# A change to a kernel

A Trainium2 kernel in raw Bass. Each change is traced through the code before it is run; then its result is given, and at the end why.

## The inputs

From the reference program:

~~~python
kernel_name = 'mk_seq_preln_d1_jaxref_r4_48b1ac'
~~~

The reference program's inputs, by name, type and shape:

~~~text
L0_attn_q_x: float32 [16, 512, 256]
L0_attn_ln1_w: float32 [256]
L0_attn_ln1_b: float32 [256]
L0_attn_wq: float32 [256, 256]
L0_attn_bq: float32 [256]
L0_attn_wk: float32 [256, 256]
L0_attn_bk: float32 [256]
L0_attn_wv: float32 [256, 256]
L0_attn_bv: float32 [256]
L0_attn_wo: float32 [256, 256]
L0_attn_bo: float32 [256]
L0_attn_ln2_w: float32 [256]
L0_attn_ln2_b: float32 [256]
L0_attn_fc_w: float32 [256, 1024]
L0_attn_fc_b: float32 [1024]
L0_attn_proj_w: float32 [1024, 256]
L0_attn_proj_b: float32 [256]
L0_ffn_gate_w: float32 [8, 256]
L0_ffn_w_up: float32 [8, 768, 256]
L0_ffn_w_down: float32 [8, 256, 384]
L0_ffn_sg_gate: float32 [384, 256]
L0_ffn_sg_up: float32 [384, 256]
L0_ffn_sg_down: float32 [256, 384]
~~~

## The kernel

This version passes the check below. Parts that the changes do not touch are left out, as marked.

~~~python
from contextlib import ExitStack
import concourse.bass as bass
from concourse import mybir
FP32 = mybir.dt.float32
BF16 = mybir.dt.bfloat16
INT32 = mybir.dt.int32
UINT32 = mybir.dt.uint32
ALU = mybir.AluOpType
ACT = mybir.ActivationFunctionType
AX = mybir.AxisListType
P = 128
TOKENS = 16 * 512
D = 256
KC = D // P
HEADS = 16
HD = D // HEADS
MLP = 4 * D
FCH = MLP // P
EXPERTS = 8
HALF = 384
HCH = HALF // P
TPB = 4
BLOCK = TPB * P
BLOCKS = TOKENS // BLOCK
EPS = 1e-5
SUB = 2
TILE = SUB * P
REGION = TOKENS + TILE
SORTED_TILES = 2 * TOKENS // TILE + EXPERTS - 1
SPARE_TILES = EXPERTS
ROW = D + 4
C_TOK, C_W0, C_W1, C_E0 = D, D + 1, D + 2, D + 3
EXU = KC * 2 * HALF
EXW = EXU + HCH * D
POOL_TILE = 3
SPLIT = 2
POOL_HEADS = 6
RANKS_AT = 5
ORDER = (POOL_TILE, 0, 1, 2)
POOL_STEPS = 14
HH = HEADS * HD
def build(nc, x, wqkv, b_tok, ln1w, ln1b, ln2w, ln2b, wo, fc_w, fc_b, proj_w, gate_w, sg_up, sg_down,
          experts, out):
    ctx = ExitStack()
    with ctx:
        def sb(name, shape, dt=FP32):
            return ctx.enter_context(nc.sbuf_tensor(name, shape, dt))
        def sem(name):
            return ctx.enter_context(nc.semaphore(name))
        x_blk = x.rearrange("(b t p) d -> b p t d", t=TPB, p=P)
        out_blk = out[0:TOKENS, :].rearrange("(b t p) d -> b p t d", t=TPB, p=P)
        rows_sorted = nc.dram_tensor("rows_sorted", [EXPERTS * REGION + SPARE_TILES * TILE, ROW], FP32,
# ... lines 53 to 74 left out
        prod = sb("prod", [P, HEADS * HH])
# ... lines 76 to 125 left out
        def carver(buffer):
            used = [0]
            def piece(n):
                used[0] += n
                assert used[0] <= buffer.shape[1]
                return buffer[:, used[0] - n:used[0]]
            return piece
# ... lines 133 to 153 left out
        def bank(name):
            return ctx.enter_context(nc.psum_tensor(name, [P, 512], FP32))
        p_xT, p_q0, p_q1, p_v, p_b0, p_b1, p_b2, p_b3 = (
            bank(n) for n in ("p_xT", "p_q0", "p_q1", "p_v", "p_b0", "p_b1", "p_b2", "p_b3"))
        p_qk = (p_q0, p_q1)
        def small(j):
            used = [D]
            def piece(n):
                used[0] += n
                assert used[0] <= 2 * D
                return p_qk[j][:, used[0] - n:used[0]]
            return (piece(2 * TPB).rearrange("p (t s) -> p t s", s=2),
                    piece(2 * TPB).rearrange("p (t s) -> p t s", s=2),
                    piece(3 * HEADS))
        _, mv_b, _ = small(1)
        den = [small(j)[2] for j in range(2)]
        tail_0, tail_1 = (b[:, D + 64:2 * D] for b in p_qk)
        neg_top = tail_1[:, 0:TPB]
        first2 = tail_1[:, 32:32 + 2 * TPB].rearrange("p (s t) -> p s t", s=2)
        rank = tail_0[:, 48:48 + TPB * EXPERTS].rearrange("p (t e) -> p t e", t=TPB)
        gap_1 = tail_0[:, 80:80 + TPB]
        shared_bank = (p_b2, p_b3, p_b0, p_b2, p_b3, p_b2)
        shared_last = (p_b2, p_b3) * HCH
        p_route = p_xT[:, D:2 * D]
        LOGITS, RANKS = 0, 2 * TPB * EXPERTS
        gu_banks, y_bank = ((p_q0, p_q1, p_v), (p_b0, p_b1, p_b2)), p_b3
        weights_in = [sem(f"weights_in{j}") for j in range(3)]
        experts_in = sem("experts_in")
        pool_const = sem("pool_const")
        const_ready = sem("const_ready")
        tmp_ready = sem("tmp_ready")
        bias_ready = sem("bias_ready")
        xin_loaded = sem("xin_loaded")
        ln1_sum = sem("ln1_sum")
# ... lines 188 to 223 left out
        x1_read = sem("x1_read")
# ... lines 225 to 230 left out
        rows_ready = sem("rows_ready")
# ... lines 232 to 243 left out
        up_psum = sem("up_psum")
        up_taken = sem("up_taken")
# ... lines 246 to 255 left out
        tables_ready = sem("tables_ready")
# ... lines 257 to 268 left out
        def wait(eng, s, value):
            if not isinstance(value, int) or value > 0:
                eng.wait_ge(s, value)
        def stand_alone(eng):
            eng.sem_inc(waits_passed, 1)
        class Chain:
            def __init__(self, eng, s):
                self.eng, self.s, self.base, self.n = eng, s, 0, 0
            def __call__(self, ins):
                self.later(ins)
                self.sync()
            def later(self, ins):
                self.n += 1
                ins.then_inc(self.s, 1)
                return self.n
            def reached(self, n):
                self.eng.wait_ge(self.s, self.base + n)
            def sync(self):
                self.eng.wait_ge(self.s, self.base + self.n)
            def enter(self, done, per_round):
                self.before, self.per_round = self.base + self.n, per_round
                self.base, self.n = self.before + done * per_round, 0
            def leave(self, rounds):
                assert self.n == self.per_round, f"{self.n} steps in a round"
                self.base, self.n = self.before + rounds * self.per_round, 0
        def announce(eng, ins, s, value):
            ins.then_inc(s, 1)
            eng.wait_ge(s, value)
        FIRST, PAIRS = 4, (BLOCKS - 6) // 2
        def periods(eng, body, chain=None, steps=0):
            for c in range(FIRST):
                body(c, c)
            with eng.Fori(0, PAIRS) as m:
                if chain:
                    chain.enter(m, steps)
                body(2 * m + FIRST, 0)
                body(2 * m + FIRST + 1, 1)
                if chain:
                    chain.leave(PAIRS)
            for c in range(FIRST + 2 * PAIRS, BLOCKS + 3):
                body(c, c)
        def stages(c):
            return (not isinstance(c, int) or c < BLOCKS, not isinstance(c, int) or c < BLOCKS - 1,
                    *(not isinstance(c, int) or s <= c < BLOCKS + s for s in (1, 2, 3)))
        block = ctx.enter_context(nc.Block())
        @block.sync
        def _(sp):
            sp.dma_start(xin[:], x_blk[0]).then_inc(xin_loaded, 16)
            for dst, src in ((wqkv_sb, wqkv), (ln_sb[:, 0, :], ln1w), (ln_sb[:, 1, :], ln1b),
                             (ln_sb[:, 2, :], ln2w), (ln_sb[:, 3, :], ln2b), (fcb_sb, fc_b)):
                sp.dma_start(dst[:] if dst in (wqkv_sb, fcb_sb) else dst, src).then_inc(weights_in[0], 16)
            sp.dma_start(prod[:, 0:5 * D], b_tok.to_broadcast([P, 5 * D])).then_inc(weights_in[0], 16)
            for dst, src in ((wo_sb, wo), (fc_sb, fc_w), (proj_sb, proj_w)):
                sp.dma_start(dst[:], src).then_inc(weights_in[1], 16)
# ... lines 323 to 331 left out
            def body(c, j):
                core, more, stage_b, stage_c, stage_d = stages(c)
                if stage_b:
                    wait(sp, x1_read, 2 * (c - 1))
                    sp.dma_start(xres[:], x_blk[bass.ds(c - 1, 1)].rearrange("b p t d -> p (b t) d")
                                 ).then_inc(xres_loaded, 16)
# ... lines 338 to 341 left out
                if isinstance(c, int) and c in (1, 2):
                    for e in range((c - 1) * EXPERTS // 2, c * EXPERTS // 2):
                        sp.dma_start(exp_dn[:, e, :], experts[e, :, EXU:EXW]).then_inc(experts_in, 16)
                if stage_d and (core or stage_b):
                    store(c, j)
            def store(c, j):
                wait(sp, out_ready, c - 2)
                sp.dma_start(out_blk[bass.ds(c - 3, 1)].rearrange("b p t d -> p (b t) d"), x1[(j + 1) % 2][:]
                             ).then_inc(out_stored, 16)
            periods(sp, body)
            def load(k, j):
                row = sp.value_load(tab_row[0:1, bass.ds(k, 1)], min_val=0,
                                    max_val=EXPERTS * REGION + (SPARE_TILES - 1) * TILE)
                wait(sp, gT_psum, k - 1)
                wait(sp, xg_meta, k - 1)
                sp.dma_start(xg[j], rows_sorted[bass.ds(row, TILE), :].rearrange("(a p) r -> p a r", p=P)
                             ).then_inc(xg_loaded[j], 16)
            def load_up(k, j):
                e = sp.value_load(tab_ei[0:1, bass.ds(k, 1)], min_val=0, max_val=EXPERTS - 1)
                wait(sp, gu_psum, HCH * (k - 1))
                sp.dma_start(exp_up[j][:], experts[bass.ds(e, 1), :, 0:EXU].rearrange("a p n -> p (a n)")
                             ).then_inc(up_loaded[j], 16)
            sp.wait_ge(tables_ready, 1)
            load_up(0, 0)
            load_up(1, 1)
            sp.wait_ge(pads_at, 1)
            sp.wait_ge(init_stored, 48)
            for e in range(EXPERTS):
                row = sp.value_load(pad_at[0:1, e:e + 1], min_val=0, max_val=EXPERTS * REGION - TILE)
                sp.dma_start(rows_sorted[bass.ds(row, TILE), :],
                             rows_sorted[EXPERTS * REGION:EXPERTS * REGION + TILE, :]).then_inc(pads_stored, 16)
            sp.wait_ge(pads_stored, 16 * EXPERTS)
            sp.wait_ge(scattered, 16 * 2 * TPB * BLOCKS)
            load(0, 0)
            load(1, 1)
            store(BLOCKS + 1, BLOCKS + 1)
            store(BLOCKS + 2, BLOCKS + 2)
            with sp.Fori(1, SORTED_TILES // 2) as m:
                load(2 * m, 0)
                load_up(2 * m, 0)
                load(2 * m + 1, 1)
                load_up(2 * m + 1, 1)
            load(SORTED_TILES - 1, 0)
            load_up(SORTED_TILES - 1, 0)
            sp.wait_ge(out_stored, 16 * BLOCKS)
            for j in range(2):
                sp.wait_ge(added[j], 16 * SORTED_TILES)
        @block.gpsimd
        def _(pool):
# ... lines 391 to 398 left out
            g.iota(iota_e[:], [[1, EXPERTS]], base=0, channel_multiplier=0,
                   allow_small_or_imprecise_dtypes=True).then_inc(pool_const, 1)
            g.iota(iota_r[:], [[REGION, EXPERTS]], base=0, channel_multiplier=0,
                   allow_small_or_imprecise_dtypes=True).then_inc(pool_const, 1)
            g.iota(tok[:], [[P, TPB]], base=-BLOCK, channel_multiplier=1,
                   allow_small_or_imprecise_dtypes=True).then_inc(pool_const, 1)
            g.iota(iota_p[:], [[0, 1]], base=0, channel_multiplier=1,
                   allow_small_or_imprecise_dtypes=True).then_inc(pool_const, 1)
            def halve_once(at, w, n):
                done(g.tensor_tensor(prod_pool[:, at:at + n * w], prod_pool[:, at:at + n * w],
                                     prod_pool[:, at + n * w:at + 2 * n * w], ALU.add))
            def halve(dst, at=0, first=8):
                w = dst.shape[-1]
                n = first
                while n > 1:
                    halve_once(at, w, n)
                    n //= 2
                return g.tensor_tensor(dst, prod_pool[:, at:at + w], prod_pool[:, at + w:at + 2 * w], ALU.add)
            def scores(q, k, n):
                return g.tensor_tensor(
                    prod_pool[:, 0:n * HH].rearrange("p (d h g) -> p d h g", d=HD, g=HEADS),
                    q.rearrange("p (h d) -> p d h", d=HD).unsqueeze(3).to_broadcast([P, HD, n, HEADS]),
                    k.unsqueeze(2).to_broadcast([P, HD, n, HEADS]), ALU.mult)
            def mixed(sc, v, n):
                return g.tensor_tensor(
                    prod_pool[:, 0:n * HH].rearrange("p (g h e) -> p g h e", g=HEADS, e=HD),
                    sc.rearrange("p h g -> p g h").unsqueeze(3).to_broadcast([P, HEADS, n, HD]),
                    v.unsqueeze(2).to_broadcast([P, HEADS, n, HD]), ALU.mult)
            def flat(z):
                return z.rearrange("p h e -> p (h e)")
            def by_head(k):
                return k.rearrange("p (g d) -> p d g", d=HD)
            def heads(c):
                wait(pool, feat_ready, 4 * c + SPLIT + 1)
                own = slice(HEADS, HEADS + POOL_HEADS)
                features = eqk[SPLIT % 2]
                announce(pool, scores(features[:, (HEADS - POOL_HEADS) * HD:D], by_head(features[:, D:2 * D]), POOL_HEADS),
                         share_qk_used, c + 1)
                announce(pool, halve(flat(s_pool[:, own, :])), pool_s, c + 1)
                announce(pool, mixed(s_pool[:, own, :], v_dve[SPLIT % 2][:].rearrange("p e g -> p g e"),
                                     POOL_HEADS), share_v_used, c + 1)
                announce(pool, halve(flat(qkv_pool[:, own, :])), pool_qkv, c + 1)
            def scatter(c, j):
                wait(pool, tok_written, c - 1)
                wait(pool, slots_ready, c - 1)
                stand_alone(pool)
                for s in range(2):
                    for t in range(TPB):
                        pool.indirect_dma_start(
                            out=rows_sorted[:, :],
                            out_offset=bass.IndirectOffsetOnAxis(
                                ap=slot[:, s * TPB + t:s * TPB + t + 1], axis=0),
                            in_=rows[j % 2][:, t, :], in_offset=None).then_inc(scattered, 16)
            def gate_shared(c):
                wait(pool, up_taken, 2 * HCH * (c - 2))
                announce(pool, g.tensor_tensor(sg_g[:], sg_g[:], sg_u[:], ALU.mult), shared_h, c - 2)
            def body(c, j):
# ... lines 456 to 477 left out
                if isinstance(c, int) and c == BLOCKS:
                    g.iota(iota_k, [[1, SORTED_TILES]], base=0, channel_multiplier=0,
                           allow_small_or_imprecise_dtypes=True).then_inc(pool_const, 1)
                    g.iota(iota_w, [[16, SORTED_TILES + 1]], base=0, channel_multiplier=0,
                           allow_small_or_imprecise_dtypes=True).then_inc(pool_const, 1)
            periods(pool, body, done, 2 * POOL_STEPS)
            pool.wait_ge(out_stored, 16 * BLOCKS)
            pool.wait_ge(init_stored, 48)
            pool.wait_ge(tables_ready, 1)
            def add(k, j):
                if isinstance(k, int):
# ... lines 489 to 508 left out
        def _(act):
            a = nc.scalar
            def take_x(c, u):
                n = 4 * c + u
                wait(act, xT_psum, n + 1)
                wait(act, qkv_psum, n - 1)
                for k in range(KC):
                    ins = a.activation(xnT[u % 2][:, k, :], p_xT[:, k * P:(k + 1) * P], ACT.Identity,
                                       bias=ln_sb[:, 1, k:k + 1], scale=ln_sb[:, 0, k:k + 1])
                ins.then_inc(xnT_ready, 1)
            def take_qkv(c, u):
                n = 4 * c + u
                wait(act, qkv_psum, n + 1)
                wait(act, feat_ready, n - 1)
                if u == 0:
                    wait(act, share_qk_used, c)
                a.activation(eqk[u % 2][:], p_qk[u % 2][:], ACT.Exp, bias=neg_1[:, 0:1])
                if u == 0:
                    wait(act, pool_v_used, c)
                    ins = a.activation(v_pool[:],
                                       p_v[:, 0:D].rearrange("p (e h) -> p h e", h=HEADS), ACT.Copy)
                else:
                    wait(act, pq_free, n - 1)
                    if u == SPLIT:
                        wait(act, share_v_used, c)
                    ins = a.activation(v_dve[u % 2][:].rearrange("p e h -> p (e h)"), p_v[:, 0:D], ACT.Copy)
                ins.then_inc(qkv_taken, 1)
            def norm(dst, src, scales, ready):
                for t in range(TPB):
                    a.activation(dst(t), src(t), ACT.Identity, bias=scales[:, 1, t:t + 1],
                                 scale=scales[:, 0, t:t + 1]).then_inc(ready, 1)
# ... lines 540 to 554 left out
            def ln1_scales(b):
                act.wait_ge(ln1_var, TPB * (b + 1))
                a.activation(sq_a[:, 0, :], square_a[:], ACT.Ln, bias=eps_1[:, 0:1], scale=1.0 / D).then_inc(ln1_log, 1)
                a.activation(sq_a[:, 1, :], square_a[:], ACT.Ln, bias=eps_2[:, 0:1], scale=(1.0 + EPS) / D
                             ).then_inc(ln1_log, 1)
                act.wait_ge(ln1_log, 2 * (b + 1))
                wait(act, scale_ready, b)
                a.activation(rs_a[:, 0:2], sq_a[:], ACT.Exp, scale=-0.5).then_inc(ln1_std, 1)
                act.wait_ge(ln1_std, b + 1)
                for t in range(TPB):
                    a.activation(rs_a[:, 2:4, t], rs_a[:, 0:2, t], ACT.Copy, scale=mean_a[:, t:t + 1]
                                 ).then_inc(ln1_scale, 1)
            def keep_scales(c):
                act.wait_ge(ln1_scale, TPB * (c + 1))
                wait(act, a_ready, TPB * c)
                a.activation(a_scale[:], rs_a[:, 0:4:2], ACT.Copy).then_inc(scale_ready, 1)
            def norm_1(b):
                wait(act, ln1_scale, TPB * (b + 1))
                norm(lambda t: xin[:, t, :], lambda t: xin[:, t, :], rs_a[:, 1:4:2], xhat_ready)
            def take_pair(dst, n, banks, psum, ready):
                for k, bnk in enumerate(banks):
                    wait(act, psum, KC * (n - 1) + k + 1)
                    a.activation(dst[:, k, :], bnk[:], ACT.Copy).then_inc(ready, 1)
            def take_shared(c, parts):
                wait(act, down_psum, c - 2)
                banks = shared_bank if stages(c)[2] else shared_last
                for n in parts:
                    wait(act, up_psum, 2 * HCH * (c - 2) + n + 1)
                    dst, func = ((sg_g, ACT.Silu), (sg_u, ACT.Copy))[n % 2]
                    a.activation(dst[:, n // 2, :], banks[n][:], func).then_inc(up_taken, 1)
            def rsqrt(out, var, log, std, n):
                a.activation(var, var, ACT.Ln).then_inc(log, 1)
                act.wait_ge(log, n)
                a.activation(out, var, ACT.Exp, scale=-0.5).then_inc(std, 1)
            def table(func, at=1):
                a.activation(act_tmp[:, at:at + 1], act_tmp[:, 0:1], func)
            def table_exp_ln():
                a.preload_act_table_set("natural_log_exp_and_others")
            def ln3_scales(c, j, k):
                tiles = range(TPB // 2 * k, TPB // 2 * (k + 1))
                half, n = slice(tiles[0], tiles[-1] + 1), 2 * (c - 1) + k + 1
                wait(act, x1_read, n)
                for t in tiles:
                    a.activation(act_junk[:, t, :], x1[(j + 1) % 2][:, t, :], ACT.Copy, accum_out=sum_c[:, t:t + 1]
                                 ).then_inc(ln3_sum, 1)
                act.wait_ge(ln3_sum, TPB // 2 * n)
                a.activation(mean_c[:, half], sum_c[:, half], ACT.Copy, scale=-1.0 / D).then_inc(ln3_mean, 1)
                act.wait_ge(ln3_mean, n)
                for t in tiles:
                    a.activation(act_junk[:, t, :], x1[(j + 1) % 2][:, t, :], ACT.Square, bias=mean_c[:, t:t + 1],
                                 accum_out=square_c[:, t:t + 1]).then_inc(ln3_var, 1)
                act.wait_ge(ln3_var, TPB // 2 * n)
                a.activation(sq_c[:, half], square_c[:, half], ACT.Ln, bias=eps_1[:, 0:1], scale=1.0 / D
                             ).then_inc(ln3_log, 1)
                act.wait_ge(ln3_log, n)
                wait(act, rows_ready, TPB * (c - 1))
                a.activation(rs_c[:, 0, half], sq_c[:, half], ACT.Exp, scale=-0.5).then_inc(ln3_std, 1)
                act.wait_ge(ln3_std, n)
                for t in tiles:
                    a.activation(rs_c[:, 1, t:t + 1], rs_c[:, 0, t:t + 1], ACT.Copy, scale=mean_c[:, t:t + 1]
                                 ).then_inc(ln3_scale, 1)
            def normed_rows(n, j):
                wait(act, ln3_scale, TPB * n)
                if isinstance(n, int) and n == 1:
                    act.wait_ge(init_stored, 48)
                wait(act, scattered, 16 * 2 * TPB * (n - 2))
                norm(lambda t: rows[j % 2][:, t, 0:D], lambda t: x1[j % 2][:, t, :], rs_c, rows_ready)
            def token_numbers(c, j):
                a.activation(tok[:], tok[:], ACT.Identity, bias=block_1[:, 0:1]).then_inc(tok_moved, 1)
                act.wait_ge(tok_moved, c - 1)
                a.activation(rows[j % 2][:, :, C_TOK], tok[:], ACT.Copy).then_inc(tok_written, 1)
            def body(c, j):
# ... lines 627 to 657 left out
                if stage_b:
# ... lines 659 to 663 left out
                    for f in range(FCH):
                        wait(act, fc_psum, FCH * (c - 1) + f + 1)
                        a.activation(hid[:, f, :], (p_b2, p_b3)[f % 2][:], ACT.Gelu,
                                     bias=fcb_sb[:, f:f + 1]).then_inc(gelu_ready, 1)
                        if more:
                            ln1_sums(c + 1, f)
                table_exp_ln()
                if stage_c:
                    wait(act, gap_ready, c - 1)
                    a.activation(gap_e[:], gap[:], ACT.Exp).then_inc(gap_exp, 1)
                if core:
                    take_qkv(c, 3)
                if more:
                    ln1_scales(c + 1)
                    norm_1(c + 1)
                    take_x(c + 1, 0)
                    take_x(c + 1, 1)
                    take_qkv(c + 1, 0)
                if stage_b:
                    ln3_scales(c, j, 0)
                    ln3_scales(c, j, 1)
                if more:
                    take_qkv(c + 1, 1)
                if stage_c:
                    table(ACT.Silu)
                    take_shared(c, range(2))
                    if stage_b and not core:
                        normed_rows(c, j + 1)
                    take_shared(c, range(2, 4))
                if more:
                    take_x(c + 1, 2)
                if stage_c:
                    take_shared(c, range(4, 2 * HCH))
            act.wait_ge(pool_const, 3)
            act.wait_ge(tmp_ready, 1)
            table_exp_ln()
            for i in range(2 * TPB):
                ln1_sums(0, i)
            ln1_scales(0)
            norm_1(0)
            act.wait_ge(weights_in[0], 16 * 7)
            take_x(0, 0)
            take_x(0, 1)
            take_qkv(0, 0)
            take_qkv(0, 1)
            take_x(0, 2)
            periods(act, body)
            def take_gT(k, j):
                act.wait_ge(gT_psum, k + 1)
                wait(act, gu_psum, HCH * (k - 1))
                a.activation(xgT[j], p_xT[:], ACT.Copy).then_inc(gT_ready, 1)
            def silu(k, j):
                for i in range(HCH):
                    act.wait_ge(gu_psum, HCH * k + i + 1)
                    wait(act, hg_ready, HCH * (k - 1) + i + 1)
                    a.activation(hact[:, i * TILE:(i + 1) * TILE], gu_banks[j][i][:, 0:TILE], ACT.Silu
                                 ).then_inc(g_act, 1)
            def weigh(k, j):
                act.wait_ge(y_psum, k + 1)
                act.wait_ge(w_ready, k + 1)
                for h in range(SUB):
                    wait(act, added[h], 16 * (k - 1))
                    a.activation(yg[j][:, h * D:(h + 1) * D], y_bank[:, h * D:(h + 1) * D], ACT.Copy,
                                 scale=w_row[j][:, h:h + 1]).then_inc(y_ready, 1)
            act.wait_ge(tables_ready, 1)
            take_gT(0, 0)
            take_gT(1, 1)
            silu(0, 0)
            def step(k, j):
                take_gT(k + 2, j)
                silu(k + 1, 1 - j)
                weigh(k, j)
# ... lines 736 to 745 left out
        def _(dve):
            v = nc.vector
            done = Chain(dve, dve_done)
            def stats(src, mv):
                for t in range(TPB):
                    done.later(v.bn_stats(st6[:, t, :], src(t)))
                averages(mv)
            def averages(mv):
                done.sync()
                stand_alone(dve)
                for t in range(TPB):
                    done.later(v.bn_aggr(mv[:, t, :], st6[:, t, :]))
                done.sync()
            def scales_b(std, scale, c):
                wait(dve, std, c)
                v.scalar_tensor_tensor(rs_b[:, 1, :], mv_b[:, :, 0], -1.0, rs_b[:, 0, :],
                                                     ALU.mult, ALU.mult).then_inc(scale, 1)
            def features(c, u):
                n = 4 * c + u
                wait(dve, qkv_taken, n + 1)
                y, e = p_qk[u % 2], eqk[u % 2]
                def feature(out, lo, hi):
                    return v.scalar_tensor_tensor(out[:, lo:hi], e[:, lo:hi], 1.0, y[:, lo:hi], ALU.min, ALU.max)
                if u == 0:
                    done.later(feature(fqk_pool, 0, D))
                    swapped, k_e, k_y = (z[:, D:2 * D].rearrange(f"p ({order}) -> p g d", d=HD)
                                         for z, order in ((fqk_pool, "d g"), (e, "g d"), (y, "g d")))
                    v.scalar_tensor_tensor(swapped, k_e, 1.0, k_y, ALU.min, ALU.max).then_inc(feat_ready, 1)
                else:
                    own = own_heads(u) * HD
                    done.later(feature(e, D, 2 * D))
                    if own < D:
                        done.later(feature(e, own, D))
                    feature(y, 0, own).then_inc(feat_ready, 1)
                    dve.wait_ge(feat_ready, n + 1)
            def own_heads(u):
                return HEADS - POOL_HEADS if u == SPLIT else HEADS
            def products_1(u):
                done.sync()
                n = own_heads(u)
                done.later(v.tensor_tensor(
                    prod[:, 0:n * HH].rearrange("p (h g d) -> p h g d", h=n, g=HEADS),
                    p_qk[u % 2][:, 0:n * HD].rearrange("p (h d) -> p h d", h=n).unsqueeze(2)
                    .to_broadcast([P, n, HEADS, HD]),
                    eqk[u % 2][:, D:2 * D].rearrange("p (g d) -> p g d", d=HD).unsqueeze(1)
                    .to_broadcast([P, n, HEADS, HD]), ALU.mult))
            def sums_1(u, lo, hi):
                done.sync()
                done.later(v.tensor_reduce(
                    p_qk[u % 2][:, lo * HEADS:hi * HEADS],
                    prod[:, lo * HH:hi * HH].rearrange("p (a d) -> p a d", d=HD), AX.X, ALU.add))
            def totals(u, at):
                done.sync()
                n = own_heads(u)
                done.later(v.tensor_reduce(at, p_qk[u % 2][:, 0:n * HEADS].rearrange("p (h g) -> p h g", h=n),
                                           AX.X, ALU.add))
            def products_2(c, u, free):
                done.sync()
                n = own_heads(u)
                ins = v.tensor_tensor(
                    prod[:, 0:n * HH].rearrange("p (h e g) -> p h e g", h=n, e=HD),
                    p_qk[u % 2][:, 0:n * HEADS].rearrange("p (h g) -> p h g", h=n).unsqueeze(2)
                    .to_broadcast([P, n, HD, HEADS]),
                    v_dve[u % 2][:].unsqueeze(1).to_broadcast([P, n, HD, HEADS]), ALU.mult)
                if free:
                    announce(dve, ins, pq_free, 4 * c + u + 1)
                else:
                    done.later(ins)
            def sums_2(u):
                done.sync()
                n = own_heads(u)
                done.later(v.tensor_reduce(
                    qkv[u % 2][:, 0:n].rearrange("p h e -> p (h e)"),
                    prod[:, 0:n * HH].rearrange("p (a g) -> p a g", g=HEADS), AX.X, ALU.add))
            def guard(at, src=None):
                done.later(v.tensor_scalar(at, at if src is None else src, 1e-6, None, ALU.add))
            def inverse(at):
                done.later(v.reciprocal(at, at))
            def divide(t, lo, src, at):
                n = src.shape[1]
                return v.tensor_tensor(
                    attn[:, t, lo * HD:(lo + n) * HD].rearrange("p (h e) -> p h e", h=n), src,
                    at.unsqueeze(2).to_broadcast([P, n, HD]), ALU.mult)
            def release(c, u):
                done.sync()
                dve.sem_inc(pq_free, 1)
            def residual_1(c):
                wait(dve, a_ready, TPB * c)
                wait(dve, wo_psum, c)
                flat = xmid[:].rearrange("p t d -> p (t d)")
                for k, bnk in enumerate((p_b2, p_b3)):
                    done.later(v.tensor_tensor(flat[:, 512 * k:512 * k + 512],
                                               flat[:, 512 * k:512 * k + 512], bnk[:], ALU.add))
                done.sync()
                stats(lambda t: xmid[:, t, :], mv_b)
                v.tensor_scalar(sq_b[:], mv_b[:, :, 1], 1.0, EPS, ALU.mult, ALU.add).then_inc(ln2_var, 1)
            def residual_2(c, j, k):
                x1_b = x1[(j + 1) % 2]
                if k == 0:
                    wait(dve, xsum_ready, 16 * c)
                    wait(dve, out_stored, 16 * (c - 2))
                    wait(dve, rows_ready, TPB * (c - 2))
                flat, res = (z[:].rearrange("p t d -> p (t d)") for z in (x1_b, xres))
                wait(dve, proj_psum, 2 * (c - 1) + k + 1)
                v.tensor_tensor(flat[:, 512 * k:512 * k + 512], res[:, 512 * k:512 * k + 512], (p_b0, p_b1)[k][:],
                                ALU.add).then_inc(x1_read, 1)
            def choose(c, j):
                wait(dve, logits_psum, c - 1)
# ... lines 854 to 892 left out
            def weights(c, j):
                wait(dve, gap_exp, c - 1)
                done(v.tensor_scalar(gap_1, gap_e[:], 1.0, None, ALU.add))
                done(v.reciprocal(gap_1, gap_1))
                done(v.tensor_copy(rows[j % 2][:, :, C_W0], gap_1))
                v.tensor_tensor(rows[j % 2][:, :, C_W1], gap_e[:], gap_1, ALU.mult).then_inc(slots_ready, 1)
            def finish(c, j):
                wait(dve, down_psum, c - 2)
                flat = x1[(j + 1) % 2][:].rearrange("p t d -> p (t d)")
                done.later(v.tensor_tensor(flat[:, 0:512], flat[:, 0:512], p_b0[:], ALU.add))
                v.tensor_tensor(flat[:, 512:1024], flat[:, 512:1024], p_b1[:], ALU.add).then_inc(out_ready, 1)
            def body(c, j):
                core, more, stage_b, stage_c, stage_d = stages(c)
# ... lines 906 to 952 left out
                if stage_d and not stage_b:
                    finish(c, j)
                if core:
                    guard(den_0[:, 0:n])
                    sums_2(2)
# ... lines 958 to 960 left out
                    done.later(divide(1, 0, qkv[0][:, 0:n], den_0[:, 0:n]))
                    if stage_c:
                        dve.wait_ge(slots_ready, c - 1)
                    release(c, 2)
                    products_1(3)
                    sums_1(3, 0, HEADS)
                    totals(3, total[:, 0:HEADS])
                if stage_b:
                    residual_2(c, j, 0)
                if core:
                    wait(dve, pool_s, c + 1)
                    done.later(v.tensor_reduce(total[:, HEADS:], s_pool[:], AX.X, ALU.add))
                    products_2(c, 3, True)
                if stage_b:
                    residual_2(c, j, 1)
                if core:
                    if more:
                        wait(dve, pool_qk_used, c + 1)
                        features(c + 1, 0)
                        dve.wait_ge(feat_ready, 4 * c + 5)
                        stand_alone(dve)
                    done.sync()
                    guard(den_0[:, 0:2 * HEADS + POOL_HEADS], total[:])
                    sums_2(3)
                    inverse(den_0[:, 0:2 * HEADS + POOL_HEADS])
                if core:
                    wait(dve, pool_qkv, c + 1)
                    done.sync()
                    done.later(divide(POOL_TILE, 0, qkv_pool[:, 0:HEADS, :], den_0[:, HEADS:2 * HEADS]))
# ... lines 990 to 992 left out
                    done.sync()
                    if more:
                        dve.sem_inc(pq_free, 1)
            done(v.memset(neg_1[:], -1.0))
# ... lines 997 to 1026 left out
            def tables():
# ... lines 1028 to 1052 left out
                v.scalar_tensor_tensor(tab_row, tab_e, float(REGION), tab_first, ALU.mult, ALU.add
                                       ).then_inc(tables_ready, 1)
            def gate_last():
                wait(dve, shared_h, BLOCKS - 1)
                for i in range(HCH):
                    wait(dve, up_taken, 2 * HCH * (BLOCKS - 1) + 2 * (i + 1))
                    ins = v.tensor_tensor(sg_g[:, i, :], sg_g[:, i, :], sg_u[:, i, :], ALU.mult)
                    if i < HCH - 1:
                        done.later(ins)
                    else:
                        done.sync()
                        announce(dve, ins, shared_h, BLOCKS)
            for c in range(BLOCKS + 3):
                body(c, c)
            def keep_meta(k, j):
                dve.wait_ge(xg_loaded[j], 16 * (k // 2 + 1) if isinstance(k, int) else 8 * (k - j) + 16)
                announce(dve, v.tensor_copy(meta, xg[j][:, :, D:ROW]), xg_meta, k + 1)
            def meta_weights(k, j):
                for h in range(SUB):
                    wait(dve, added[h], 16 * (k - 1))
                tok_c, w0, w1, e0 = (meta[:, :, i - D] for i in (C_TOK, C_W0, C_W1, C_E0))
                mine, first, second = (w_tmp[:, i * SUB:(i + 1) * SUB] for i in range(3))
                done.later(v.tensor_copy(tok_i[j], tok_c))
                done(v.tensor_scalar(mine, e0, tab_e[:, bass.ds(k, 1)], None, ALU.is_equal))
                done.later(v.scalar_tensor_tensor(second, mine, 0.0, w1, ALU.is_equal, ALU.mult))
                done(v.tensor_tensor(first, mine, w0, ALU.mult))
                announce(dve, v.tensor_tensor(w_row[j], first, second, ALU.add), w_ready, k + 1)
            def gated(k, j):
                wait(dve, y_psum, k - 1)
                for i in range(HCH):
                    dve.wait_ge(g_act, HCH * k + i + 1)
                    at = slice(i * TILE, (i + 1) * TILE)
                    v.tensor_tensor(hgT[j][:, at], hact[:, at], gu_banks[j][i][:, TILE:2 * TILE], ALU.mult
                                    ).then_inc(hg_ready, 1)
            def tile(k, j):
                keep_meta(k, j)
                gated(k, j)
                meta_weights(k, j)
# ... lines 1091 to 1099 left out
        def _(pe):
            t_ = nc.tensor
            def project_x(c, u, part):
                n = 4 * c + u
                if part == "T":
                    wait(pe, xhat_ready, TPB * (c + 1))
                    wait(pe, xnT_ready, n)
                    for k in range(KC):
                        ins = t_.transpose(p_xT[:, k * P:(k + 1) * P],
                                           xin[:, ORDER[u], k * P:(k + 1) * P], ident[:])
                    ins.then_inc(xT_psum, 1)
                else:
                    wait(pe, xnT_ready, n + 1)
                    wait(pe, qkv_taken, n)
                    wait(pe, pq_free, n - 1)
                    parts = ((p_qk[u % 2], 0, 512), (p_v, 512, 768))
                    for bnk, lo, hi in parts:
                        for k in range(KC):
                            t_.matmul(bnk[:, 0:hi - lo], xnT[u % 2][:, k, :], wqkv_sb[:, k, lo:hi],
                                      start=k == 0, stop=False)
                    if isinstance(n, int) and n == 0:
                        pe.wait_ge(bias_ready, 1)
                    for bnk, lo, hi in parts:
                        ins = t_.matmul(bnk[:, 0:hi - lo], ones_bf[:], bias_bf[:, lo:hi],
                                        start=False, stop=True)
                    ins.then_inc(qkv_psum, 1)
            def transpose_block(src, banks, ready, tile_ready=None):
                for t in range(TPB):
                    if tile_ready:
                        tile_ready(t)
                    for k, bnk in enumerate(banks):
                        ins = t_.transpose(bnk[:, t * P:(t + 1) * P], src[:, t, k * P:(k + 1) * P], ident[:])
                        if t == TPB - 1:
                            ins.then_inc(ready, 1)
            def to_tokens(src, chunks, w, banks, bias_at, ready, at_last_chunk=None, between=None,
                          per_bank=False, tiles=range(TPB)):
                for t in tiles:
                    o = banks[t // 2][:, (t % 2) * D:(t % 2 + 1) * D]
                    if t >= 2 and between:
                        between(t - 2)
                    for k in range(chunks):
                        if t == 0 and k == chunks - 1 and at_last_chunk:
                            at_last_chunk()
                        ins = t_.matmul(o, src[:, k, t * P:(t + 1) * P], w[:, k, :], start=k == 0,
                                        stop=bias_at is None and k == chunks - 1)
                    if bias_at is not None:
                        ins = t_.matmul(o, ones_bf[:], bias_bf[:, bias_at:bias_at + D], start=False, stop=True)
                    if t % 2 == 1 and (t == TPB - 1 or per_bank):
                        ins.then_inc(ready, 1)
            def body(c, j):
                core, more, stage_b, stage_c, stage_d = stages(c)
                if stage_b:
                    wait(pe, attn_ready, c)
                    wait(pe, x1_read, 2 * (c - 1))
                    wait(pe, up_taken, 2 * HCH * (c - 3) + 3)
                    transpose_block(attn, (p_b0, p_b1), attnT_psum)
                if core:
                    project_x(c, 3, "T")
                if stage_b:
                    if isinstance(c, int) and c == 1:
                        pe.wait_ge(const_ready, 1)
                        pe.wait_ge(weights_in[1], 16 * 3)
                        pe.wait_ge(weights_in[2], 16 * 3)
                    wait(pe, up_taken, 2 * HCH * (c - 2))
                    wait(pe, attnT_ready, KC * (c - 1) + 1)
                    to_tokens(bT, KC, wo_sb, (p_b2, p_b3), 3 * D, wo_psum,
                              at_last_chunk=lambda: wait(pe, attnT_ready, KC * c))
                if stage_c:
                    transpose_block(rows[j % 2], (p_b0, p_b1), x3T_psum,
                                    lambda t: wait(pe, rows_ready, TPB * (c - 2) + t + 1))
                if core:
                    project_x(c, 2, "P")
                if stage_c:
                    logits(c)
                if stage_d:
                    down(c, range(TPB - 1 if stage_b else TPB // 2 if stage_c else TPB))
                if stage_c and not stage_b:
                    ranks(c)
                    down(c, range(TPB // 2, TPB))
                if stage_b:
                    transpose_block(hnorm, (p_b2, p_b3), hT_psum,
                                    lambda t: wait(pe, h_ready, TPB * (c - 1) + t + 1))
                    if stage_d:
                        down(c, range(TPB - 1, TPB))
                    wait(pe, hT_ready, KC * (c - 1) + 1)
                    for f in range(FCH):
# ... lines 1186 to 1194 left out
                        if f == RANKS_AT and stage_c:
                            ranks(c)
                if core:
                    project_x(c, 3, "P")
                if stage_b:
                    wait(pe, gelu_ready, FCH * c - 1)
                    wait(pe, out_ready, c - 2)
                    if stage_c and more:
                        wait(pe, ranks_read, c - 1)
                    def next_x(u):
                        project_x(c + 1, u, "T")
                        if u == 1:
                            project_x(c + 1, 0, "P")
                    to_tokens(hid, FCH, proj_sb, (p_b0, p_b1), 4 * D, proj_psum,
                              at_last_chunk=lambda: wait(pe, gelu_ready, FCH * c),
                              between=next_x if more else None, per_bank=True)
                elif more:
                    project_x(c + 1, 0, "T")
                    project_x(c + 1, 1, "T")
                    project_x(c + 1, 0, "P")
                if stage_c and stage_b:
                    shared_up(c, range(1))
                if more:
                    project_x(c + 1, 1, "P")
                if stage_c and stage_b:
                    shared_up(c, range(1, 4))
                if more:
                    project_x(c + 1, 2, "T")
                if stage_c and stage_b:
                    shared_up(c, range(4, 2 * HCH))
                elif stage_c:
                    shared_up(c)
            def logits(c):
                if isinstance(c, int):
                    wait(pe, xnT_ready, 4 * min(c + 1, BLOCKS))
                    wait(pe, ranks_read, c - 2)
                else:
                    wait(pe, xnT_ready, 4 * (c + 1))
                wait(pe, x3T_ready, KC * (c - 1))
                for t in range(TPB):
                    for k in range(KC):
                        at = LOGITS + t * EXPERTS
                        ins = t_.matmul(p_route[:, at:at + EXPERTS], x3T[:, k, t * P:(t + 1) * P],
                                        gate_sb[:, k, :], start=k == 0, stop=k == KC - 1)
                ins.then_inc(logits_psum, 1)
            def shared_up(c, parts=range(2 * HCH)):
                three = stages(c)[2]
                for n in parts:
                    if three and n == 2:
                        wait(pe, x1_read, 2 * c - 1)
                    if n >= 2:
                        earlier = {2: 0, 3: 1, 4: 2, 5: 4}[n] if three else n - 1
                        wait(pe, up_taken, 2 * HCH * (c - 2) + earlier)
                    lo = (n % 2) * HALF + (n // 2) * P
                    bnk = (shared_bank if three else shared_last)[n]
                    for k in range(KC):
                        ins = t_.matmul(bnk[:], sgup_sb[:, k, lo:lo + P], x3T[:, k, :],
                                        start=k == 0, stop=k == KC - 1)
                    ins.then_inc(up_psum, 1)
            def down(c, tiles):
                wait(pe, shared_h, c - 2)
                if isinstance(c, int) and c == BLOCKS + 2:
                    wait(pe, out_ready, c - 3)
                to_tokens(sg_g, HCH, sgdn_sb, (p_b0, p_b1), None, down_psum, tiles=tiles)
            def ranks(c):
                wait(pe, chosen_ready, c - 1)
                for t in range(TPB + 1):
                    o = p_route[:, RANKS + t * EXPERTS:RANKS + (t + 1) * EXPERTS]
                    for s in range(t):
                        ins = t_.matmul(o, ones_bf[:], chosen[:, s, :], start=s == 0, stop=s == TPB - 1)
                    if t < TPB:
                        t_.matmul(o, before_bf[:], chosen[:, t, :], start=t == 0, stop=True)
                ins.then_inc(ranks_psum, 1)
            pe.wait_ge(pool_const, 6)
# ... lines 1269 to 1275 left out
            def expert(k):
                return pe.value_load(tab_ei[0:1, bass.ds(k, 1)], min_val=0, max_val=EXPERTS - 1)
            def exp_w(e, lo, hi):
                return exp_dn[:, bass.ds(e, 1), lo:hi].rearrange("p a n -> p (a n)")
            def gT(k, j):
                pe.wait_ge(xg_loaded[j], 16 * (k // 2 + 1) if isinstance(k, int) else 8 * (k - j) + 16)
                wait(pe, gT_ready, k)
                for c in range(KC):
                    for h in range(SUB):
                        ins = t_.transpose(p_xT[:, (c * SUB + h) * P:(c * SUB + h + 1) * P],
                                           xg[j][:, h, c * P:(c + 1) * P], ident[:])
                ins.then_inc(gT_psum, 1)
            def gate_up(k, j):
                pe.wait_ge(up_loaded[j], 16 * (k // 2 + 1) if isinstance(k, int) else 8 * (k - j) + 16)
                pe.wait_ge(gT_ready, k + 1)
                wait(pe, hg_ready, HCH * (k - 1))
                for i in range(HCH):
                    for part in range(2):
                        for c in range(KC):
                            at = c * 2 * HALF + part * HALF + i * P
                            ins = t_.matmul(gu_banks[j][i][:, part * TILE:(part + 1) * TILE],
                                            exp_up[j][:, at:at + P], xgT[j][:, c * TILE:(c + 1) * TILE],
                                            start=c == 0, stop=c == KC - 1)
                    ins.then_inc(gu_psum, 1)
            def down(k, j, e):
                pe.wait_ge(hg_ready, HCH * (k + 1))
                wait(pe, y_ready, SUB * k)
                for h in range(SUB):
                    for i in range(HCH):
                        at = i * D
                        ins = t_.matmul(y_bank[:, h * D:(h + 1) * D],
                                        hgT[j][:, i * TILE + h * P:i * TILE + (h + 1) * P], exp_w(e, at, at + D),
                                        start=i == 0, stop=i == HCH - 1)
                ins.then_inc(y_psum, 1)
            pe.wait_ge(tables_ready, 1)
            pe.wait_ge(experts_in, 16 * EXPERTS)
            gT(0, 0)
# ... lines 1313 to 1315 left out
            def step(k, j):
                gT(k + 2, j)
                gate_up(k + 1, 1 - j)
                down(k, j, expert(k))
# ... lines 1320 to 1329 left out
def kernel(**inputs):
# ... lines 1331 to 1333 left out
    def get(name):
        return np.asarray(inputs["L0_" + name])
    def rows_of(w):
        return w.reshape(-1, P, w.shape[-1]).transpose(1, 0, 2)
    def inner(w):
        return w.reshape(-1, HEADS, HD).swapaxes(1, 2).reshape(w.shape)
# ... lines 1340 to 1364 left out
    for name, a in arrays.items():
        feeds[f"in_{name}"] = np.ascontiguousarray(a)
        args.append(nc.dram_tensor(f"in_{name}", list(a.shape), mybir.dt.from_np(a.dtype),
                                   kind="ExternalInput").ap())
    args.append(nc.dram_tensor("out_rows", [TOKENS + TILE, D], FP32, kind="ExternalOutput").ap())
# ... lines 1370 to 1373 left out
~~~

## The check

Each version is built for the chip and then run in the instruction-level simulator with its race detector on. The run must end, and the outputs must be finite and agree with the reference within bounds. A version can fail by a data race, a semaphore race, a deadlock, NaN or inf, wrong values, a read of memory that it has not written, or a refusal by the build. The simulator fills memory that was never written with NaN and refuses most reads of bytes that still belong to an earlier tile.

## Change 1, to the kernel above

~~~diff
--- before.py
+++ after.py
@@ -172,7 +172,7 @@
         first2 = tail_1[:, 32:32 + 2 * TPB].rearrange("p (s t) -> p s t", s=2)
         rank = tail_0[:, 48:48 + TPB * EXPERTS].rearrange("p (t e) -> p t e", t=TPB)
         gap_1 = tail_0[:, 80:80 + TPB]
-        shared_bank = (p_b2, p_b3, p_b0, p_b2, p_b3, p_b2)
+        shared_bank = (p_b2, p_b3, p_b0, p_b1, p_b2, p_b3)
         shared_last = (p_b2, p_b3) * HCH
         p_route = p_xT[:, D:2 * D]
         LOGITS, RANKS = 0, 2 * TPB * EXPERTS
@@ -361,15 +361,15 @@
                 wait(sp, gu_psum, HCH * (k - 1))
                 sp.dma_start(exp_up[j][:], experts[bass.ds(e, 1), :, 0:EXU].rearrange("a p n -> p (a n)")
                              ).then_inc(up_loaded[j], 16)
-            sp.wait_ge(tables_ready, 1)
-            load_up(0, 0)
-            load_up(1, 1)
             sp.wait_ge(pads_at, 1)
             sp.wait_ge(init_stored, 48)
             for e in range(EXPERTS):
                 row = sp.value_load(pad_at[0:1, e:e + 1], min_val=0, max_val=EXPERTS * REGION - TILE)
                 sp.dma_start(rows_sorted[bass.ds(row, TILE), :],
                              rows_sorted[EXPERTS * REGION:EXPERTS * REGION + TILE, :]).then_inc(pads_stored, 16)
+            sp.wait_ge(tables_ready, 1)
+            load_up(0, 0)
+            load_up(1, 1)
             sp.wait_ge(pads_stored, 16 * EXPERTS)
             sp.wait_ge(scattered, 16 * 2 * TPB * BLOCKS)
             load(0, 0)
@@ -679,7 +679,7 @@
                     take_x(c + 1, 0)
                     take_x(c + 1, 1)
                     take_qkv(c + 1, 0)
-                if stage_b:
+                if stage_b and (more or not core):
                     ln3_scales(c, j, 0)
                     ln3_scales(c, j, 1)
                 if more:
@@ -694,6 +694,10 @@
                     take_x(c + 1, 2)
                 if stage_c:
                     take_shared(c, range(4, 2 * HCH))
+                if core and not more:
+                    table_exp_ln()
+                    ln3_scales(c, j, 0)
+                    ln3_scales(c, j, 1)
             act.wait_ge(pool_const, 3)
             act.wait_ge(tmp_ready, 1)
             table_exp_ln()
@@ -799,12 +803,13 @@
                 n = own_heads(u)
                 done.later(v.tensor_reduce(at, p_qk[u % 2][:, 0:n * HEADS].rearrange("p (h g) -> p h g", h=n),
                                            AX.X, ALU.add))
-            def products_2(c, u, free):
+            def products_2(c, u, free, lo=0, hi=None):
                 done.sync()
-                n = own_heads(u)
+                hi = own_heads(u) if hi is None else hi
+                n = hi - lo
                 ins = v.tensor_tensor(
-                    prod[:, 0:n * HH].rearrange("p (h e g) -> p h e g", h=n, e=HD),
-                    p_qk[u % 2][:, 0:n * HEADS].rearrange("p (h g) -> p h g", h=n).unsqueeze(2)
+                    prod[:, lo * HH:hi * HH].rearrange("p (h e g) -> p h e g", h=n, e=HD),
+                    p_qk[u % 2][:, lo * HEADS:hi * HEADS].rearrange("p (h g) -> p h g", h=n).unsqueeze(2)
                     .to_broadcast([P, n, HD, HEADS]),
                     v_dve[u % 2][:].unsqueeze(1).to_broadcast([P, n, HD, HEADS]), ALU.mult)
                 if free:
@@ -970,10 +975,11 @@
                 if core:
                     wait(dve, pool_s, c + 1)
                     done.later(v.tensor_reduce(total[:, HEADS:], s_pool[:], AX.X, ALU.add))
-                    products_2(c, 3, True)
+                    products_2(c, 3, False, 0, half)
                 if stage_b:
                     residual_2(c, j, 1)
                 if core:
+                    products_2(c, 3, True, half, HEADS)
                     if more:
                         wait(dve, pool_qk_used, c + 1)
                         features(c + 1, 0)
@@ -1151,7 +1157,7 @@
                 if stage_b:
                     wait(pe, attn_ready, c)
                     wait(pe, x1_read, 2 * (c - 1))
-                    wait(pe, up_taken, 2 * HCH * (c - 3) + 3)
+                    wait(pe, up_taken, 2 * HCH * (c - 3) + 4)
                     transpose_block(attn, (p_b0, p_b1), attnT_psum)
                 if core:
                     project_x(c, 3, "T")
@@ -1165,6 +1171,7 @@
                     to_tokens(bT, KC, wo_sb, (p_b2, p_b3), 3 * D, wo_psum,
                               at_last_chunk=lambda: wait(pe, attnT_ready, KC * c))
                 if stage_c:
+                    wait(pe, up_taken, 2 * HCH * (c - 3) + 4)
                     transpose_block(rows[j % 2], (p_b0, p_b1), x3T_psum,
                                     lambda t: wait(pe, rows_ready, TPB * (c - 2) + t + 1))
                 if core:
@@ -1213,11 +1220,11 @@
                     project_x(c + 1, 1, "T")
                     project_x(c + 1, 0, "P")
                 if stage_c and stage_b:
-                    shared_up(c, range(1))
+                    shared_up(c, range(2))
                 if more:
                     project_x(c + 1, 1, "P")
                 if stage_c and stage_b:
-                    shared_up(c, range(1, 4))
+                    shared_up(c, range(2, 4))
                 if more:
                     project_x(c + 1, 2, "T")
                 if stage_c and stage_b:
@@ -1240,11 +1247,10 @@
             def shared_up(c, parts=range(2 * HCH)):
                 three = stages(c)[2]
                 for n in parts:
-                    if three and n == 2:
-                        wait(pe, x1_read, 2 * c - 1)
-                    if n >= 2:
-                        earlier = {2: 0, 3: 1, 4: 2, 5: 4}[n] if three else n - 1
-                        wait(pe, up_taken, 2 * HCH * (c - 2) + earlier)
+                    if three and n in (2, 3):
+                        wait(pe, x1_read, 2 * c - 3 + n)
+                    elif n >= 2:
+                        wait(pe, up_taken, 2 * HCH * (c - 2) + n - (3 if three else 1))
                     lo = (n % 2) * HALF + (n // 2) * P
                     bnk = (shared_bank if three else shared_last)[n]
                     for k in range(KC):
~~~

### Trace

1. The diff in order.
   - `shared_bank`: n=3 moves to p_b1, n=4 to p_b2 and n=5 to p_b3.
   - SP: `tables_ready` and two `load_up` calls move behind the pad DMAs.
   - ACT: `ln3_scales` at the period that is core but not `more` moves to the end, after a new `table_exp_ln()`.
   - DVE: `products_2` takes lo/hi; u=3 is split around `residual_2(c, j, 1)`, and `pq_free` comes from the second part.
   - PE: the attnT wait goes from +3 to +4; the same wait is added before the rows transpose; `shared_up` is grouped 0-1, 2-3, 4-5; its waits are rewritten.

2. Numbers: BLOCKS is 16, HCH 3, FCH 8. Shared periods run c=2..17, and period c's takes bring `up_taken` to 6(c-2)+1..6(c-1). `three` is `stage_b`, true to c=16.

3. Are p_b2 and p_b3 free for n=0,1, which have no wait? Their last readers are the Gelu activations. `at_last_chunk=lambda: wait(pe, gelu_ready, FCH * c)` runs at t=0 of the proj product, earlier on PE. Both are free.

4. Do n=2 and n=3 overwrite proj before it is added? `residual_2` k=0 reads p_b0 and raises `x1_read` to 2(c-1)+1 = 2c-1; k=1 reads p_b1 and raises it to 2c. The new wait is 2c-3+n: 2c-1 for n=2 and 2c for n=3. At c=2 these are 3 and 4, at c=16 31 and 32. Bank and count match.

5. n=4 reuses p_b2 from n=0 and waits 6(c-2)+1; n=5 reuses p_b3 from n=1 and waits 6(c-2)+2. `take_shared` counts n+1, so each wait covers exactly the prior reader. For `three` false the expression is n-1 as before, matching p_b2/p_b3 alternation.

6. Next period's writes. `transpose_block(attn, (p_b0, p_b1), ...)` in period c follows n=2,3 of period c-1, takes 6(c-3)+3 and +4. The wait is now +4. For c=1,2 it is negative and skipped, with no earlier shared product; c=3 gives 4. p_b2/p_b3 are written by the wo product after `wait(pe, up_taken, 2 * HCH * (c - 2))`, covering all six.

7. c=17 has no `stage_b`, so neither of those waits. The added one is 6*14+4 = 88, covering p_b0/p_b1 before the rows transpose. Who covers p_b2/p_b3 from n=4,5 of period 16, takes 89 and 90, before `shared_last`? `down(c, range(... TPB // 2 ...))` comes first and waits `shared_h` 15; Pool announces that in `gate_shared(17)` after `up_taken` 6*15 = 90. So 90 is reached before PE touches p_b2.

8. Does regrouping make a cycle? ACT does `take_qkv(c + 1, 1)` before any take, needing `project_x(c+1, 1, "P")`. PE issues shared n=0,1 without waits, then that projection. n=2,3 need only DVE's residuals. n=4 needs take 0, which ACT reaches after the projection. `take_x(c+1, 2)` comes after takes 2,3 on ACT and needs the T that PE issues between n=3 and n=4. No edge points back.

9. The later `pq_free`: the PE waiter on 4c+4 is `project_x(c+1,1,"P")` (n=4c+5, waits n-1). The increment now follows `residual_2(c,j,1)`, which needs `proj_psum` 2c. PE produces that before the waiting projection; inside the proj product, `next_x` runs the T parts and `project_x(c+1,0,"P")`, which waits only 4c+3, given by `release(c, 2)`. ACT's `take_x(c+1,0)` and `take_x(c+1,1)` do not wait on 4c+4. No cycle. The increment order 4c+3, 4c+4, then 4c+5 from the closing `sem_inc` is kept, so `announce` still waits a value only its own instruction reaches.

10. Data of the split. The first part writes `prod[:, 0:half*HH]` after `done.sync()`, so after sums_1 and totals. The second reads p_q1 columns half*16..256 and v_dve[1]; p_q1 and v_dve[1] are rewritten by the projection and `take_qkv(c+1,1)`, both waiting 4c+4, after the second part. The second part's `done.sync()` covers the first, and `announce` waits for itself, so `sums_2(3)` reads a full `prod`. The Trainium skill's Vector page warns that a same-engine read after write needs a semaphore; both parts have one. Each part still has one PSUM and one SBUF input, which the skill's PSUM page permits. `prod` is 4096 wide and hi is HEADS, in range.

11. Is `half` bound in the DVE `body`? That body is partly left out (906-952), where `n` and `den_0` are also defined. The printed lines do not decide it. DVE unrolls every period, so Chain step counts do not have to match `leave`.

12. SP. `pads_at` is raised in unseen lines. Can it depend on `load_up`? Only `gate_up` waits `up_loaded`; its DVE consumer `gated(0)` follows `keep_meta(0)`, which needs `load`, issued after the pads in both versions. So `pads_at` cannot have come from there. The pads now run before `tables_ready`; each pad address is read behind `pads_at`, and `init_stored` 48 still guards the DMA source. Pad rows are issued before `scattered` is waited on, as before; rows past an expert's count appear disjoint from scattered rows, though the computation is left out. `load_up` only moves later, so it keeps its `tables_ready` order.

13. ACT at c=15. `more` is false and `core` true, so the first place is skipped and the last runs; for c=16 `not core` keeps the first; symbolic c has `more` true. Does anything before the new place need ln3 of c=15? take_shared(15) needs `up_psum` and `down_psum` 13, neither using it. The printed consumer `normed_rows(n)` waits `ln3_scale` TPB*n; block counter 15 is used in period 16, after this on ACT. The wait `rows_ready` 56 is met by normed_rows(14), which PE's period-15 rows transpose already needed.

14. x1[0], read by the delayed ln3 at c=15, is next written by `finish(17)`. That waits `down_psum` 15, produced by PE from shared results of period 16, whose ACT takes follow ln3(15). Could `residual_2(16)` hit it? That writes x1[1]. The Ln and Exp run after `table_exp_ln()`, so Silu's set is replaced first.

15. Weighing: no fault follows from the printed lines. The riskiest access is shared n=3 into p_b1, closed by `wait(pe, x1_read, 2 * c - 3 + n)` on one side and the +4 `up_taken` wait on the other. Residual doubt lies in `half`, `act_junk` and the pad tables, defined out of sight. The forecast is a pass.

Verdict before the run: it passes the check (chance of passing: 85 in 100).

### Result

The version passed the check. It also gave the right result on a Trainium2 chip.

## Why change 1 passed

A near version failed with a data race:

~~~text
PsumBankConflict: PSUM bank conflict (core 0): PE WRITE(p_b0) and the earlier Activation READ(p_b0) both use PSUM bank 4, partitions 0-31, and nothing orders them: the earlier instruction is Activation instruction #1489 and engine PE is only synchronized with Activation instructions through #1485.
Prior Instruction I-2868 : ACT Activation wait:S[up_psum]>=87 out=[dt.float32@sg_g_set+512:[[1536, 128], [1, 512]]] in=[dt.float32@p_b0_set:[[512, 128], [1, 512]], 0, 1, 0] func=ActivationFunctionType.Silu  update:S[up_taken]++1
[cut]
~~~

From that version to this one:

~~~diff
--- before.py
+++ after.py
@@ -1172,4 +1172,5 @@
                               at_last_chunk=lambda: wait(pe, attnT_ready, KC * c))
                 if stage_c:
+                    wait(pe, up_taken, 2 * HCH * (c - 3) + 4)
                     transpose_block(rows[j % 2], (p_b0, p_b1), x3T_psum,
                                     lambda t: wait(pe, rows_ready, TPB * (c - 2) + t + 1))
~~~

The weakest place is period c=17. There `stage_b` is false, so PE skips both the attnT wait and the wo wait on `up_taken`, yet `transpose_block(rows[j % 2], (p_b0, p_b1), ...)` still writes p_b0. The added `wait(pe, up_taken, 2 * HCH * (c - 3) + 4)` gives 6*14+4 = 88, which covers the period-16 reads of p_b0 (take 87) and p_b1 (take 88).

The near version lacks only that line. Its message names the pair's memory: an ACT Silu read of `p_b0_set` with `wait:S[up_psum]>=87`, which is 6*14+3, n=2 of c=16, against a PE write of p_b0. PE was synchronized only through #1485, while the read is #1489. Likely the four norms of `normed_rows(16)`, issued between takes n=1 and n=2, explain the gap: `rows_ready` for tile 0 orders PE behind the first norm only.

In the kernel before the change, the n=5 entry `5: 4` made PE wait for 6*14+4 = 88 within period 16, so take 87 was already covered. The new n=5 wait reaches only 86. The rule is in the message and in the Trainium skill's PSUM page: two engines on one bank and quadrant must be ordered. The near version on a chip: not run.

The trace in hindsight. The forecast was right. Step 7 decided it: it saw that c=17 "has no `stage_b`", computed 88 and noted that the added line covers p_b0 and p_b1. It did not observe that the old n=5 wait had given that cover, nor that `rows_ready` cannot.

Recounted: `x1_read` 3 and 4 at c=2, 31 and 32 at c=16; `up_taken` 88 to 90; `rows_ready` 56; `pq_free` 4c+4.

Step 11 left `half` open in the omitted part of `body`, and step 12 rested partly on unseen table code ("appear disjoint"). Steps 7 and 13 rely on call sites in omitted lines. The passing run settles that `half` is bound and that the moved pads neither hang nor corrupt this run.

To carry over. When a change rotates PSUM banks or loosens a later wait, list which old waits also covered other banks' readers, and check the drain periods where a stage flag drops the remaining waits.
